# A change to a kernel

A Trainium2 kernel in raw Bass for eight cores. Each change is traced through the code before it is run; then its result is given, and at the end why.

## The inputs

From the reference program:

~~~python
kernel_name = 'mk_prb_d1_jaxref_1024_2ffdf8'
def setup_inputs(seed: int = 0):
    np.random.seed(seed)
    _w = jnp.asarray
    def _L0_attn_setup():
        import jax, jax.numpy as jnp
        import numpy as np
        D_MODEL = 1024
        D_STATE = 128
        D_CONV = 4
        EXPAND = 2
        HEADDIM = 64
        D_INNER = EXPAND * D_MODEL
        NHEADS = D_INNER // HEADDIM
        CONV_DIM = D_INNER + 2 * D_STATE
        D_IN_PROJ = 2 * D_INNER + 2 * D_STATE + NHEADS
        EPS = 1e-05
        B, L = (2, 4096)
        key = jax.random.key(seed)
        ks = jax.random.split(key, 8)
        return {'x': jax.random.normal(ks[0], (B, L, D_MODEL), dtype=jnp.float32), 'in_proj_w': jax.random.normal(ks[1], (D_MODEL, D_IN_PROJ), dtype=jnp.float32) * 0.02, 'conv_w': jax.random.normal(ks[2], (D_CONV, CONV_DIM), dtype=jnp.float32) * 0.2, 'conv_b': jnp.zeros((CONV_DIM,), dtype=jnp.float32), 'norm_w': jnp.ones((D_INNER,), dtype=jnp.float32), 'out_proj_w': jax.random.normal(ks[3], (D_INNER, D_MODEL), dtype=jnp.float32) * 0.02, 'dt_bias': jax.random.normal(ks[4], (NHEADS,), dtype=jnp.float32) * 0.1, 'A_log': jax.random.normal(ks[5], (NHEADS,), dtype=jnp.float32) * 0.1, 'D': jnp.ones((NHEADS,), dtype=jnp.float32)}
    _L0_attn_in = _L0_attn_setup()
    def _L0_ffn_setup():
        import jax, jax.numpy as jnp
        import numpy as np
        NUM_EXPERTS = 8
        TOP_K = 2
        N_EMBD = 1024
        B, T = (4, 2048)
        key = jax.random.key(seed)
        k_x, k_g, k_e = jax.random.split(key, 3)
        x = jax.random.normal(k_x, (B, T, N_EMBD), dtype=jnp.float32)
        scale = 1.0 / np.sqrt(N_EMBD)
        gate_w = jax.random.uniform(k_g, (NUM_EXPERTS, N_EMBD), dtype=jnp.float32, minval=-scale, maxval=scale)
        expert_w = jax.random.uniform(k_e, (NUM_EXPERTS, N_EMBD, N_EMBD), dtype=jnp.float32, minval=-scale, maxval=scale)
        return {'x': x, 'gate_w': gate_w, 'expert_w': expert_w}
    _L0_ffn_in = _L0_ffn_setup()
    _d = {
        "L0_attn_x": _L0_attn_in["x"],
        "L0_attn_in_proj_w": _L0_attn_in["in_proj_w"],
        "L0_attn_conv_w": _L0_attn_in["conv_w"],
        "L0_attn_conv_b": _L0_attn_in["conv_b"],
        "L0_attn_norm_w": _L0_attn_in["norm_w"],
        "L0_attn_out_proj_w": _L0_attn_in["out_proj_w"],
        "L0_attn_dt_bias": _L0_attn_in["dt_bias"],
        "L0_attn_A_log": _L0_attn_in["A_log"],
        "L0_attn_D": _L0_attn_in["D"],
        "L0_ffn_gate_w": _L0_ffn_in["gate_w"],
        "L0_ffn_expert_w": _L0_ffn_in["expert_w"],
    }
    _x0 = _d["L0_attn_x"]
    _d["L0_attn_x"] = jax.random.normal(jax.random.fold_in(jax.random.key(seed), 1), (8, 2048, 1024), dtype=_x0.dtype)
    del _x0
    return _d
~~~

## The kernel

This version passes the check below. Parts that the changes do not touch are left out, as marked.

~~~python
import numpy as np
import ml_dtypes
import concourse.bass as bass
import concourse.mybir as mybir
from concourse.bass_utils import run_bass_kernel_spmd
from contextlib import ExitStack
F32 = mybir.dt.float32
BF16 = mybir.dt.bfloat16
U32 = mybir.dt.uint32
I32 = mybir.dt.int32
BF = ml_dtypes.bfloat16
AF = mybir.ActivationFunctionType
# ... lines 13 to 15 left out
D = 1024
DI = 2048
NH = 32
HP = 64
NCH = 16
NK = 8
NE = 8
NSLOT = 39
EPS = 1e-5
NXC = 6
G_AFTER = [4, 7, 10, 13]
NXU = 36
NZU = 64
C_CW = 0
# ... lines 30 to 45 left out
B_ID = 0
B_LTS = 128
B_ONE = 256
# ... lines 49 to 51 left out
def unit(n):
    if n < 16:
# ... lines 54 to 60 stand in the diff
        self.of = {}
    def add(self, key):
        self.of[key] = self.n
        self.n += 1
def transpose_uses():
    r = Ring()
    for c in range(8):
        r.add(("xn", c))
    for n in range(NXU):
# ... lines 70 to 83 left out
def build_nc():
# ... lines 85 to 103 left out
    with ExitStack() as top:
        E = top.enter_context
        def sem(name):
            return E(nc.semaphore(name))
# ... lines 108 to 118 left out
        xn_act = sem("xn_act")
        xn_pool = sem("xn_pool")
        xn_tr = sem("xn_tr")
        xn_ev = sem("xn_ev")
        dl_mm = sem("dl_mm")
        dl_ev = sem("dl_ev")
        xh_mm = sem("xh_mm")
        halo = sem("halo")
        xb_ev = sem("xb_ev")
# ... lines 128 to 134 stand in the diff
        z_st = [sem("z_st%d" % i) for i in range(4)]
# ... lines 136 to 142 left out
        dec = sem("dec")
# ... lines 144 to 150 left out
        mhalf = sem("mhalf")
        xnd_st = sem("xnd_st")
        hot = sem("hot")
        ids_mm = sem("ids_mm")
        ids_ev = sem("ids_ev")
# ... lines 156 to 166 left out
        sz_ld = [sem("sz_ld%d" % i) for i in range(3)]
# ... lines 168 to 175 stand in the diff
        yb_ev = sem("yb_ev")
# ... lines 177 to 184 left out
        rms = sem("rms")
        o_mm = sem("o_mm")
        fin = sem("fin")
        out_st = [sem("out_st%d" % i) for i in range(NXC)]
        base = (nc.sbuf_base + 63) // 64 * 64
        def at(name, cols, dt, off):
            return nc.alloc_sbuf_tensor_at(name, [128, cols], dt, offset=off)
        o = base
        CF = at("CF", C_END, F32, o)
        o += C_END * 4 + 56
        o = (o + 63) // 64 * 64
        CB = at("CB", B_END, BF16, o)
# ... lines 197 to 215 left out
        SS = at("SS", NCH, F32, o)
# ... lines 217 to 224 stand in the diff
        o += 128
        RSTD = at("RSTD", NCH, F32, o)
        o += 64
        DVB = at("DVB", NH, BF16, o)
        o += 64
# ... lines 230 to 236 stand in the diff
        BFM = at("BFM", L, BF16, o)
# ... lines 238 to 240 left out
        BGO = o
        BTM = at("BTM", L, BF16, BGO)
        GT = at("GT", L, BF16, BGO + L * 2)
        SXF = [at("SXF%d" % i, D, BF16, BGO + i * 2048) for i in range(3)]
# ... lines 245 to 247 left out
        XNO = o
        XN = at("XN", NK * L, BF16, XNO)
        WOUT = at("WOUT", 16 * D, BF16, XNO)
# ... lines 251 to 262 left out
        DTR = at("DTR", 512, F32, room(0, 5))
# ... lines 264 to 267 left out
        LOG = at("LOG", 128, F32, r)
# ... lines 269 to 300 left out
        HOTP = [at("HOTP%d" % i, D, BF16, room(3, 5 + i)) for i in range(2)]
        HOTV = [at("HOTV%d" % i, 8 * 200, BF16, room(1 + i, 5))
                for i in range(2)]
# ... lines 304 to 309 stand in the diff
        p += 16384
        XB = [at("XB%d" % i, 1028, BF16, p + i * 2080) for i in range(2)]
        XTT = [at("XTT%d" % i, D, BF16, p + i * 2080) for i in range(2)]
        p += 2 * 2080
        ACC = [at("ACC%d" % i, D, F32, p + i * 4096) for i in range(2)]
        YST = [at("YST%d" % i, D, BF16, p + i * 4096) for i in range(2)]
# ... lines 316 to 323 left out
        def rooms(name, n, cols, dt, first=()):
            nonlocal w
            size = cols * (4 if dt == F32 else 2)
            made = []
            for i in range(n):
                if i < len(first):
                    made.append(at("%s%d" % (name, i), cols, dt, first[i]))
                else:
                    made.append(at("%s%d" % (name, i), cols, dt, w))
                    w += size
            return made
        SX = rooms("SX", 3, DI, BF16, SXO)
        SZ = rooms("SZ", 3, DI, BF16)
        DTX = rooms("DTX", 2, DI, BF16, [WZO, XSTO])
# ... lines 338 to 344 stand in the diff
        GG = rooms("GG", 2, DI, BF16)
        GTT = rooms("GTT", 2, DI, BF16)
        assert w <= WEO + 8 * 16384
        PA = E(nc.psum_tensor([128, 2048], F32))
        PT = E(nc.psum_tensor([128, 1024], F32))
        PZ = E(nc.psum_tensor([128, 1024], F32))
        PTB = PT[:].bitcast(BF16)
        ident = CB[:, B_ID:B_ID + 128]
        def v3(ap, a):
            return ap.rearrange("p (a b) -> p a b", a=a)
# ... lines 355 to 363 left out
        STORED = [n for n in range(NXU) if unit(n)[0] >= 2]
        sx_no = {n: i for i, n in enumerate(STORED)}
        def read_out(key):
# ... lines 367 to 373 left out
            if kind == "ids":
                return ids_ev, 2
# ... lines 376 to 379 left out
        def tp_wait(e, key):
            n = tp.of[key]
            if n >= 2:
                event, count = read_out(tp_order[n - 2])
# ... lines 384 to 396 stand in the diff
                            ).then_inc(x_ld[c], 16)
            def store_x(n):
                m = sx_no[n]
                ft, half = unit(n)
# ... lines 401 to 415 stand in the diff
                if c < 8:
                    e.wait_ge(xn_act, c + 1)
                elif c % 2:
                    e.wait_ge(xn_act, 8 + (c - 7) // 2)
                else:
                    e.wait_ge(xn_pool, (c - 6) // 2)
                e.dma_start(out=xnd[c * 128:(c + 1) * 128, :], in_=XNT[c][:]
                            ).then_inc(xnd_st, 16)
# ... lines 424 to 429 left out
            e.dma_start(out=CB[:, 128:], in_=d["cb"][:, 128:]
# ... lines 431 to 444 stand in the diff
                if kt == 0:
                    e.wait_ge(z_mm, NZU)
# ... lines 447 to 455 left out
            def chunk_x(c):
                b = c % 3
                if c == 2:
                    e.wait_ge(e_mm, NSLOT)
# ... lines 460 to 464 left out
            def chunk_z(c):
                b = c % 3
                if c == 0:
                    e.wait_ge(e_mm, NSLOT)
# ... lines 469 to 471 left out
            def chunk_res(c):
                b = c % NXC
                if c >= NXC:
                    e.wait_ge(out_st[b], 16 * (c // NXC))
                e.dma_start(out=XC[b][:], in_=d["x"][c * 128:(c + 1) * 128, :]
                            ).then_inc(xc_ld[b], 16)
            def chunk_out(c):
                b = c % NXC
                e.wait_ge(fin, c + 1)
                e.dma_start(out=out[c * 128:(c + 1) * 128, :], in_=XC[b][:]
                            ).then_inc(out_st[b], 16)
            def last_out():
                c = NCH - 1
                b = c % NXC
                for j in range(2):
                    sl = slice(j * 512, j * 512 + 512)
                    e.wait_ge(fin, NCH + j)
                    e.dma_start(out=out[c * 128:(c + 1) * 128, sl],
                                in_=XC[b][:, sl]).then_inc(out_st[b], 16)
# ... lines 491 to 515 left out
            for b in range(NXC):
                extra = 1 if b == (NCH - 1) % NXC else 0
                e.wait_ge(out_st[b], 16 * ((NCH - 1 - b) // NXC + 1 + extra))
        def prog_gpsimd(e):
            def proj_weights(ft):
                b, nth = wt_of(ft)
                if nth == 2:
                    e.wait_ge(xh_mm, 8 + b + 1)
                if nth == 3:
                    e.wait_ge(xh_mm, 16 + 2 * b + 2)
                e.dma_start(out=WT[b][:], in_=d["wx"][ft]
                            ).then_inc(wt_ld[b], 16)
            def z_weights(blk):
                if blk >= 2:
                    e.wait_ge(z_mm, 16 * (blk - 1))
                e.dma_start(out=WZ[blk % 2][:], in_=d["wz"][blk]
                            ).then_inc(wz_ld[blk % 2], 16)
            def expert_row(i, k):
                e.dma_start(out=WE[k][:, i * D:(i + 1) * D],
                            in_=d["we"][i][:, k * D:(k + 1) * D]
                            ).then_inc(we_ld, 16)
            def expert(i):
                for k in range(NK):
                    expert_row(i, k)
            def rstd_of(c):
                e.wait_ge(ln_st, c + 1)
                e.tensor_scalar(RSTD[:, c:c + 1], MV[:, 2 * c + 1:2 * c + 2],
                                EPS, None, ALU.add).then_inc(rstd, 1)
                e.wait_ge(rstd, 2 * c + 1)
                e.tensor_tensor(RSTD[:, c:c + 1], RSTD[:, c:c + 1], MHALF[:],
                                ALU.pow).then_inc(rstd, 1)
                e.wait_ge(rstd, 2 * c + 2)
            def shift_of(c):
                e.tensor_scalar(NB[:, c:c + 1], MV[:, 2 * c:2 * c + 1],
                                RSTD[:, c:c + 1], -1.0, ALU.mult, ALU.mult
                                ).then_inc(nbias, 1)
            def slot_in(s):
# ... lines 553 to 558 stand in the diff
                    out=XST[s % 3][:], out_offset=None, in_=xnd,
                    in_offset=bass.IndirectOffsetOnAxis(
                        ap=IDX[:, s:s + 1], axis=0)
                ).then_inc(xs_ld[s % 3], 16)
            e.dma_start(out=WDG[:], in_=d["wdg"]).then_inc(wdg_ld, 16)
            proj_weights(0)
# ... lines 565 to 579 stand in the diff
                shift_of(c + 1)
# ... lines 581 to 617 stand in the diff
                if c == 0:
# ... lines 619 to 625 stand in the diff
                        ap=PU1[:, c:c + 1], axis=0)).then_inc(y1_ld[b], 16)
            def add_second(c):
                b = c % NXC
                e.wait_ge(y1_ld[b], 16 * (c // NXC + 1))
                e.indirect_dma_start(
                    out=U[b][:], out_offset=None, in_=ysd,
                    in_offset=bass.IndirectOffsetOnAxis(
# ... lines 633 to 655 stand in the diff
                    e.wait_ge(xn_act, c + 1)
                elif c % 2:
                    e.wait_ge(xn_act, 8 + (c - 7) // 2)
                else:
                    e.wait_ge(xn_pool, (c - 6) // 2)
# ... lines 661 to 663 left out
                dst = tpb(("xn", c), True)
                for k in range(NK):
                    li = e.transpose(dst[:, k * 128:(k + 1) * 128],
                                     XNT[c][:, k * 128:(k + 1) * 128], ident)
                li.then_inc(xn_tr, 1)
            def dt_gate(c):
# ... lines 670 to 677 stand in the diff
                                  WDG[:, k * 40:(k + 1) * 40],
                                  start=(k == 0), stop=(k == NK - 1))
                li.then_inc(dl_mm, 1)
            def x_proj(n):
                ft, half = unit(n)
                b, nth = wt_of(ft)
# ... lines 684 to 691 left out
                for k, j in order:
                        if n == 0 and k == 0:
                            e.wait_ge(xn_ev, 4 * (j + 1))
                        li = e.matmul(
# ... lines 696 to 698 left out
                            XN[:, k * L + half * D + j * 512:
                               k * L + half * D + (j + 1) * 512],
                            start=(k == 0), stop=(k == NK - 1))
                li.then_inc(xh_mm, 1)
# ... lines 703 to 715 stand in the diff
                li.then_inc(z_mm, 1)
            def segments():
# ... lines 718 to 722 left out
                dst = tpb(("seg", 1))
                e.matmul(dst[:, 0:480], CF[:, C_MAFT:C_MAFT + 128],
# ... lines 725 to 728 left out
            def ranks():
# ... lines 730 to 732 left out
                dst = tpb(("rank", 0))
# ... lines 734 to 741 left out
                for c in range(NCH):
                    li = e.matmul(dst[:, 128:136], CB[:, B_ONE:B_ONE + 128],
                                  MSUM[:, c * 8:(c + 1) * 8],
                                  start=(c == 0), stop=(c == NCH - 1))
                li.then_inc(rank_mm, 1)
            def slot_ids(g):
                if g == 0:
                    tp_wait(e, ("ids", 0))
                dst = tpb(("ids", 0))[:, 0:200]
                e.wait_ge(hot, g + 1)
                for i in range(8):
                    li = e.matmul(dst, HOTP[g % 2][:, i * 128:(i + 1) * 128],
# ... lines 754 to 756 left out
                li.then_inc(ids_mm, 1)
# ... lines 758 to 761 left out
            for n in range(NXU):
                x_proj(n)
                if n < 8:
                    xn_transpose(8 + n)
# ... lines 766 to 782 stand in the diff
                for j in range(4):
                    c = 4 * q4 + j
                    li = e.matmul(dst[:, j * 128:(j + 1) * 128],
# ... lines 786 to 788 left out
                li.then_inc(g_mm, 1)
            def slot_transpose(s):
                e.wait_ge(xs_ld[s % 3], 16 * (s // 3 + 1))
                tp_wait(e, ("slot", s))
                dst = tpb(("slot", s), True)
                for k in range(NK):
                    li = e.transpose(dst[:, k * 128:(k + 1) * 128],
                                     XST[s % 3][:, k * 128:(k + 1) * 128],
                                     ident)
                li.then_inc(st_tr, 1)
            def slot_expert(s):
                if s == 0:
                    e.wait_ge(we_ld, 16 * NK * NE)
                if s < 2:
                    e.wait_ge(acc0, NXU - 1 + s)
# ... lines 804 to 811 left out
                for k in range(NK):
                    for j in range(2):
                        li = e.matmul(
# ... lines 815 to 823 left out
                e.free_register(held.lookup((first + 512) * 2).val)
# ... lines 825 to 831 stand in the diff
                if s + 1 < NSLOT:
# ... lines 833 to 836 left out
            def p_half(c, h):
                e.wait_ge(dtx, c + 1)
                if c == 0 and h == 0:
                    e.wait_ge(e_ev, NSLOT)
# ... lines 841 to 849 left out
                for j in range(2):
                    o_ = h * 1024 + j * 512
                    li = e.matmul(PA[:, j * 512:(j + 1) * 512],
# ... lines 853 to 855 left out
                li.then_inc(p_mm, 1)
            def y_half(c, h):
# ... lines 858 to 860 left out
                if c == 0 and h == 0:
                    e.wait_ge(dtx, 1)
                    e.wait_ge(e_ev, NSLOT - 1)
# ... lines 864 to 873 left out
                for j in range(2):
                    o_ = h * 1024 + j * 512
                    li = e.matmul(PA[:, 1024 + j * 512:1536 + j * 512],
# ... lines 877 to 879 left out
                li.then_inc(y_mm, 1)
            def y_transpose(c):
                e.wait_ge(gate, c + 1)
                if c == 0:
                    e.wait_ge(st_ev, NSLOT)
                else:
                    e.wait_ge(yt_ev, 2 * c)
                for k in range(16):
                    li = e.transpose(PTB[:, k * 128:(k + 1) * 128],
                                     GG[c % 2][:, k * 128:(k + 1) * 128],
                                     ident)
                    if k % 8 == 7:
                        li.then_inc(yt_tr, 1)
            def out_proj(c):
                if c == 0:
# ... lines 895 to 901 stand in the diff
                    order = [(k, j) for j in range(2) for k in range(16)]
# ... lines 903 to 923 stand in the diff
                    y_half(0, 0)
# ... lines 925 to 936 left out
        def prog_scalar(e):
            def normalise(c):
# ... lines 939 to 941 left out
                e.activation(XNT[c][:], XR[c][:], AF.Identity,
                             scale=RSTD[:, c:c + 1], bias=NB[:, c:c + 1]
                             ).then_inc(xn_act, 1)
            def xn_out(c):
                e.wait_ge(xn_tr, c + 1)
# ... lines 947 to 949 left out
            def x_out(n):
                ft, half = unit(n)
                b = n % 2
                ps = PA[:, b * 1024:(b + 1) * 1024]
                e.wait_ge(xh_mm, n + 1)
# ... lines 955 to 960 left out
                else:
                    e.wait_ge(halo, ft + 1)
                    e.copy(XB[b][:, 0:4], HALO[:, (1 + ft) * 4:(2 + ft) * 4])
                e.copy(XB[b][:, 4:1028], ps).then_inc(xb_ev, 1)
                if n >= 2:
                    e.wait_ge(silu, n - 1)
                e.activation(ACC[b][:], ps, AF.Identity,
                             scale=CF[:, C_CW + ft * 4:C_CW + ft * 4 + 1],
                             bias=CF[:, C_CB + ft:C_CB + ft + 1]
                             ).then_inc(acc0, 1)
# ... lines 971 to 978 stand in the diff
                e.wait_ge(z_mm, u + 1)
# ... lines 980 to 996 stand in the diff
                if c < 7:
# ... lines 998 to 1000 left out
            for n in range(NXU + 1):
                if n < 4:
                    normalise(9 + 2 * n)
                if n < NXU:
# ... lines 1005 to 1019 stand in the diff
                                 ).then_inc(dt_sp, 1)
# ... lines 1021 to 1025 left out
                if n == 11:
                    e.wait_ge(seg_mm, 1)
                    e.activation(EC[:], tpb(("seg", 0)), AF.Exp)
                    e.activation(E2[:], tpb(("seg", 0)), AF.Exp, scale=-1.0
                                 ).then_inc(seg_exp, 1)
# ... lines 1031 to 1038 stand in the diff
                             AF.Identity, scale=CF[:, C_NW + kt:C_NW + kt + 1]
                             ).then_inc(wo_cast, 1)
            def slot_t_out(s):
                e.wait_ge(st_tr, s + 1)
                if s < 2:
                    e.wait_ge(conv, NXU - 1 + s)
                else:
                    e.wait_ge(e_mm, s - 1)
# ... lines 1047 to 1053 stand in the diff
                    slot_t_out(s + 1)
                if 2 <= s < 18:
                    out_weight(s - 2)
            def y_out(c, h):
# ... lines 1058 to 1060 left out
                e.copy(YB[:, h * 1024:(h + 1) * 1024],
                       PA[:, 1024:2048]).then_inc(yb_ev, 1)
            def yt_out(c, h):
                e.wait_ge(yt_tr, 2 * c + h + 1)
                if c >= 2:
                    e.wait_ge(o_mm, c - 1)
                e.copy(GTT[c % 2][:, h * 1024:(h + 1) * 1024],
                       PTB[:, h * 1024:(h + 1) * 1024]).then_inc(yt_ev, 1)
            def square(c):
                e.wait_ge(gate, c + 1)
# ... lines 1071 to 1084 stand in the diff
                if c >= 1:
                    yt_out(c - 1, 0)
                if c < NCH:
# ... lines 1088 to 1094 stand in the diff
            def stats(c):
                e.wait_ge(x_ld[c], 16)
                e.drain()
                e.bn_stats(BST[:, 0:6], XR[c][:, 0:512])
                e.bn_stats(BST[:, 6:12], XR[c][:, 512:1024])
                e.drain()
                e.bn_aggr(MV[:, 2 * c:2 * c + 2], BST[:]).then_inc(ln_st, 1)
            def x_conv(n):
                ft, half = unit(n)
# ... lines 1104 to 1106 left out
                for t in range(1, 4):
                    if t > 1:
                        e.drain()
                    li = e.scalar_tensor_tensor(
# ... lines 1111 to 1113 left out
                li.then_inc(conv, 1)
            def first_of(m, mask):
                e.drain()
                e.tensor_tensor(v3(EQ[:], NCH), v3(m, NCH),
                                inner(MXP[:], NCH, 8), ALU.is_equal)
                e.drain()
                e.tensor_tensor(v3(PRI[:], NCH), v3(EQ[:], NCH),
                                mid(CF[:, C_IOTR:C_IOTR + 8], NCH, 8),
                                ALU.mult)
                e.drain()
                e.reduce_max(MXP[:], v3(PRI[:], NCH), axis=AX.X)
                e.drain()
                e.tensor_tensor(v3(mask, NCH), v3(PRI[:], NCH),
# ... lines 1127 to 1133 stand in the diff
                                mid(CF[:, C_DTB:C_DTB + NH], NCH, NH), ALU.add)
                e.drain()
                e.scalar_tensor_tensor(DTE[:], DTR[:], -1.0, DTR[:],
                                       ALU.mult, ALU.max).then_inc(dt_abs, 1)
            def top_two():
                e.reduce_max(TOP1[:], v3(LOG[:], NCH), axis=AX.X)
                e.drain()
                e.tensor_copy(MXP[:], TOP1[:])
                first_of(LOG[:], M1[:])
                e.scalar_tensor_tensor(LG2[:], M1[:], -3e38, LOG[:],
                                       ALU.mult, ALU.add)
                e.drain()
                e.reduce_max(TOP2[:], v3(LG2[:], NCH), axis=AX.X)
                e.drain()
# ... lines 1148 to 1153 left out
            def dt_second():
# ... lines 1155 to 1157 left out
                e.drain()
# ... lines 1159 to 1163 left out
                e.drain()
                e.reciprocal(W12[:, 0:16], TOP1[:])
                e.drain()
                e.tensor_tensor(W12[:, 16:32], DLT[:], W12[:, 0:16], ALU.mult)
                e.drain()
                e.tensor_copy(WHI[:], W12[:])
                e.drain()
                e.tensor_tensor(WRES[:], W12[:], WHI[:], ALU.subtract)
                e.drain()
                e.tensor_copy(WMID[:], WRES[:])
                e.drain()
# ... lines 1175 to 1219 left out
            def one_hot(g):
# ... lines 1221 to 1246 left out
                for i, part in enumerate((WHI, WMID, WLO)):
                    li = e.tensor_tensor(
                        hv[:, :, 80 + i * 40:120 + i * 40], v3(HIT[:], 8),
                        inner(part[:, i8], 8, 40), ALU.mult)
                li.then_inc(hot, 1)
            def ids_out():
# ... lines 1253 to 1256 left out
                e.drain()
# ... lines 1258 to 1260 left out
                e.drain()
                e.tensor_copy(IDX[:], IDF[:]).then_inc(ids_ev, 1)
                e.tensor_tensor(WSL[:], WSL[:], ps[:, 160:200], ALU.add
                                ).then_inc(ids_ev, 1)
# ... lines 1265 to 1268 left out
            for n in range(NXU):
# ... lines 1270 to 1284 left out
                if n == 13:
                    e.wait_ge(cb_ld, 16)
                    e.wait_ge(xnd_st, 16 * NCH)
# ... lines 1288 to 1290 left out
                    ids_out()
# ... lines 1292 to 1299 stand in the diff
                                v3(tpb(("g", q4)), 4),
                                mid(CB[:, B_MLE:B_MLE + 128], 4, 128),
                                ALU.mult).then_inc(g_ev, 1)
            def slot_out(s):
# ... lines 1304 to 1306 left out
                e.tensor_scalar(YST[s % 2][:],
                                PA[:, (s % 2) * 1024:(s % 2 + 1) * 1024],
                                WSL[:, s:s + 1], None, ALU.mult
                                ).then_inc(e_ev, 1)
            def decay_x(c):
# ... lines 1312 to 1315 left out
                if c == 1:
                    e.wait_ge(st_tr, NSLOT)
                if c >= 2:
                    e.wait_ge(y_mm, 2 * (c - 1))
                e.tensor_tensor(v3(DTX[c % 2][:], HP), v3(SX[b][:], HP),
                                mid(DTER[:, c * NH:(c + 1) * NH], HP, NH),
                                ALU.mult).then_inc(dtx, 1)
            def skip_x(c):
                if c == 1:
                    e.wait_ge(e_mm, NSLOT)
# ... lines 1326 to 1328 left out
            def state_new(c, h):
                e.wait_ge(p_mm, 2 * c + h + 1)
                sl = slice(h * 1024, (h + 1) * 1024)
                e.tensor_tensor(v3(S[(c + 1) % 2][:, sl], 32),
                                v3(PA[:, 0:1024], 32),
                                mid(WST[:, c * NH:(c + 1) * NH], 32, NH),
                                ALU.mult).then_inc(s_new, 1)
            def decay_y(c, h):
                e.wait_ge(yb_ev, 2 * c + h + 1)
                sl = slice(h * 1024, (h + 1) * 1024)
                e.tensor_tensor(v3(T1[:, sl], 32), v3(YB[:, sl], 32),
                                mid(EC[:, c * NH:(c + 1) * NH], 32, NH),
                                ALU.mult).then_inc(t1, 1)
            def gating(c):
                b = c % 3
                e.drain()
                e.tensor_tensor(T2[:], T1[:], XD[c % 2][:], ALU.add)
# ... lines 1346 to 1348 left out
                    e.wait_ge(yt_tr, 2 * (c - 1))
# ... lines 1350 to 1364 stand in the diff
                                           ).then_inc(fin, 1)
            for s in range(NSLOT):
# ... lines 1367 to 1373 left out
                    decay_x(1)
# ... lines 1375 to 1382 stand in the diff
                    state_new(c, 1)
# ... lines 1384 to 1386 left out
                if 2 <= c + 1 < NCH:
# ... lines 1388 to 1393 stand in the diff
            blk.scalar(prog_scalar)
# ... lines 1395 to 1467 left out
~~~

## The check

Each version is built for the chip and then run in the instruction-level simulator with its race detector on. The run must end, and the outputs must be finite and agree with the reference within bounds. A version can fail by a data race, a semaphore race, a deadlock, NaN or inf, wrong values, a read of memory that it has not written, or a refusal by the build. The simulator fills memory that was never written with NaN and refuses most reads of bytes that still belong to an earlier tile.

## Change 1, to the kernel above

~~~diff
--- before.py
+++ after.py
@@ -54,7 +54,7 @@
         return n % 8, n // 8
     return 8 + (n - 16) // 2, (n - 16) % 2
 def z_after(n):
-    return 2 * (n - 7) if n >= 8 else 0
+    return 6 + 2 * (n - 7) if n >= 8 else max(n - 1, 0)
 class Ring:
     def __init__(self):
         self.n = 0
@@ -128,7 +128,7 @@
         acc0 = sem("acc0")
         conv = sem("conv")
         silu = sem("silu")
-        sx_st = [sem("sx_st%d" % i) for i in range(3)]
+        sx_st = [sem("sx_st%d" % i) for i in range(4)]
         btm_ld = sem("btm_ld")
         z_mm = sem("z_mm")
         z_ev = sem("z_ev")
@@ -168,8 +168,8 @@
         xc_ld = [sem("xc_ld%d" % i) for i in range(NXC)]
         y1_ld = [sem("y1_ld%d" % i) for i in range(NXC)]
         y2_add = [sem("y2_add%d" % i) for i in range(NXC)]
-        iroot = sem("iroot")
-        u_ev = sem("u_ev")
+        o_ev = sem("o_ev")
+        u_sum = sem("u_sum")
         dtx = sem("dtx")
         xd = sem("xd")
         y_mm = sem("y_mm")
@@ -217,8 +217,6 @@
         o += 64
         RMS = at("RMS", NCH, F32, o)
         o += 64
-        ROOT = at("ROOT", NCH, F32, o)
-        o += 64
         BST = at("BST", 12, F32, o)
         o += 64
         MV = at("MV", 2 * NCH, F32, o)
@@ -230,7 +228,6 @@
         NB = at("NB", NCH, F32, o)
         o += 64
         MHALF = at("MHALF", 1, F32, o)
-        HALF = at("HALF", 1, F32, o + 32)
         o += 64
         HALO = at("HALO", 19 * 4, BF16, o)
         o += 192
@@ -304,6 +301,7 @@
         p = o
         XSTO = p
         XST = [at("XST%d" % i, D, BF16, p + i * 2048) for i in range(3)]
+        SXF.append(at("SXF3", D, BF16, p + 4096))
         p += 3 * 2048
         WZO = p
         WZ = [at("WZ%d" % i, NK * 512, BF16, p + i * 8192) for i in range(2)]
@@ -338,7 +336,6 @@
         XD = rooms("XD", 2, DI, BF16, [WZO + 4096])
         XC = rooms("XC", NXC, D, F32)
         U = rooms("U", NXC, D, BF16)
-        UR = rooms("UR", 2, D, BF16)
         S = rooms("S", 2, DI, BF16)
         YB, T1, T2, SQJ = [rooms(n, 1, DI, BF16)[0]
                            for n in ("YB", "T1", "T2", "SQJ")]
@@ -384,13 +381,15 @@
                 e.wait_ge(event, count)
         def wt_of(ft):
             return ft % 8, ft // 8 + 1
+        def z_bank(u):
+            return u % 2 if u >= 6 else 0
         def silu_out(n):
             ft, half = unit(n)
             if ft == 0:
                 return BFM[:, half * D:(half + 1) * D]
             if ft == 1:
                 return CFM[:, half * D:(half + 1) * D]
-            return SXF[sx_no[n] % 3][:]
+            return SXF[sx_no[n] % 4][:]
         def prog_sync(e):
             def tokens(c):
                 e.dma_start(out=XR[c][:], in_=d["x"][c * 128:(c + 1) * 128, :]
@@ -401,15 +400,15 @@
                 e.wait_ge(silu, n + 1)
                 e.dma_start(out=sxd[(ft - 2) * 128:(ft - 1) * 128,
                                     half * D:(half + 1) * D],
-                            in_=SXF[m % 3][:]).then_inc(sx_st[m % 3], 16)
+                            in_=SXF[m % 4][:]).then_inc(sx_st[m % 4], 16)
             def store_z(u):
                 blk, c = u // 16, u % 16
                 e.wait_ge(z_ev, u + 1)
                 e.dma_start(out=szd[c, :, blk * 512:(blk + 1) * 512],
                             in_=ZST[u % 4][:]).then_inc(z_st[u % 4], 16)
             def all_stored():
-                for i in range(3):
-                    e.wait_ge(sx_st[i], 16 * (11 if i < 2 else 10))
+                for i in range(4):
+                    e.wait_ge(sx_st[i], 16 * 8)
                 for i in range(4):
                     e.wait_ge(z_st[i], 16 * 16)
             def store_tokens(c):
@@ -431,14 +430,16 @@
                         ).then_inc(cb_ld, 16)
             for c in range(8, NCH):
                 tokens(c)
-            for c in range(NCH):
+            for c in range(10):
                 store_tokens(c)
             for n in range(NXU + 1):
+                if n < 6:
+                    store_tokens(10 + n)
                 if n >= 1 and n - 1 in sx_no:
                     store_x(n - 1)
-                if 8 <= n < NXU:
-                    store_z(z_after(n - 1))
-                    store_z(z_after(n - 1) + 1)
+                if n < NXU:
+                    for u in range(z_after(n - 1), z_after(n)):
+                        store_z(u)
             for u in range(z_after(NXU - 1), NZU):
                 store_z(u)
             def out_weights(kt):
@@ -553,6 +554,8 @@
                 if s == 0:
                     e.wait_ge(ids_ev, 2)
                     e.wait_ge(xnd_st, 16 * NCH)
+                if s == 2:
+                    e.wait_ge(sx_st[3], 16 * 8)
                 if s >= 3:
                     e.wait_ge(st_tr, s - 2)
                 e.indirect_dma_start(
@@ -565,15 +568,17 @@
             proj_weights(1)
             e.memset(HALO[:], 0.0).then_inc(zero, 1)
             e.memset(MHALF[:], -0.5).then_inc(mhalf, 1)
-            e.memset(HALF[:], 0.5).then_inc(mhalf, 1)
-            e.wait_ge(mhalf, 2)
+            e.wait_ge(mhalf, 1)
             for c in range(8):
                 rstd_of(c)
                 shift_of(c)
-                if c >= 4:
+                if c == 4 or c == 5:
                     proj_weights(c - 2)
-            proj_weights(6)
-            proj_weights(7)
+                if c == 6:
+                    z_weights(0)
+                if c == 7:
+                    proj_weights(4)
+            proj_weights(5)
             for c in range(8, NCH, 2):
                 rstd_of(c)
                 rstd_of(c + 1)
@@ -581,37 +586,44 @@
                 e.tensor_scalar(XNT[c][:], XR[c][:], MV[:, 2 * c:2 * c + 1],
                                 RSTD[:, c:c + 1], ALU.subtract, ALU.mult
                                 ).then_inc(xn_pool, 1)
-            z_weights(0)
-            z_weights(1)
-            e.wait_ge(xn_act, 12)
-            e.wait_ge(xn_pool, 4)
-            expert(0)
-            proj_weights(8)
-            proj_weights(9)
-            expert(1)
-            proj_weights(10)
-            proj_weights(11)
-            expert(2)
-            proj_weights(12)
-            proj_weights(13)
-            expert(3)
-            proj_weights(14)
-            proj_weights(15)
-            e.wait_ge(xn_tr, NCH)
-            e.wait_ge(xnd_st, 16 * NCH)
-            expert(7)
-            z_weights(2)
-            proj_weights(16)
-            proj_weights(17)
-            e.wait_ge(dec, 1)
-            e.wait_ge(ids_ev, 2)
-            expert(5)
-            z_weights(3)
-            for ft in range(10, 18):
-                e.wait_ge(xh_mm, 2 * ft + 2)
-                expert_row(4, ft % 8)
-                expert_row(6, ft % 8)
-            for s in range(NSLOT):
+                if c < 12:
+                    proj_weights(6 + (c - 8) // 2)
+            for n in range(4, NXU + 1):
+                e.wait_ge(xh_mm, n)
+                if 9 <= n <= 16:
+                    proj_weights(n - 1)
+                if n == 10:
+                    z_weights(1)
+                if n == 17:
+                    z_weights(2)
+                if n == 18 or n == 20:
+                    proj_weights(7 + n // 2)
+                if n == 25:
+                    z_weights(3)
+                if n == 4:
+                    e.wait_ge(xn_act, 8)
+                if n == 12:
+                    e.wait_ge(xn_act, 12)
+                    e.wait_ge(xn_pool, 4)
+                if n == 20:
+                    e.wait_ge(xn_tr, NCH)
+                    e.wait_ge(xnd_st, 16 * NCH)
+                if n == 24:
+                    e.wait_ge(dec, 1)
+                    e.wait_ge(ids_ev, 2)
+                if n < 28:
+                    i = (0, 1, 2, 3, 7, 5)[(n - 4) // 4]
+                    expert_row(i, (n - 4) % 4 * 2)
+                    expert_row(i, (n - 4) % 4 * 2 + 1)
+                if n == 34:
+                    slot_in(0)
+                    slot_in(1)
+                if n >= 22 and n % 2 == 0:
+                    if n == 22:
+                        e.wait_ge(ids_ev, 2)
+                    expert_row(4, (n // 2 - 1) % 8)
+                    expert_row(6, (n // 2 - 1) % 8)
+            for s in range(2, NSLOT):
                 slot_in(s)
             def fetch_first(c):
                 b = c % NXC
@@ -619,7 +631,7 @@
                     e.wait_ge(ys_st[0], 16 * 20)
                     e.wait_ge(ys_st[1], 16 * 19)
                 if c >= NXC:
-                    e.wait_ge(u_ev, c - NXC + 1)
+                    e.wait_ge(fin, c - NXC + 1)
                 e.indirect_dma_start(
                     out=U[b][:], out_offset=None, in_=ysd,
                     in_offset=bass.IndirectOffsetOnAxis(
@@ -633,23 +645,19 @@
                         ap=PU2[:, c:c + 1], axis=0),
                     compute_op=ALU.add).then_inc(y2_add[b], 16)
             fetch_first(0)
+            fetch_first(1)
             add_second(0)
-            fetch_first(1)
-            add_second(1)
-            fetch_first(2)
             for c in range(NCH):
                 e.wait_ge(ssq, c + 1)
-                e.tensor_scalar(ROOT[:, c:c + 1], SS[:, c:c + 1], EPS, None,
+                e.tensor_scalar(RMS[:, c:c + 1], SS[:, c:c + 1], EPS, None,
                                 ALU.add).then_inc(ms_eps, 1)
                 e.wait_ge(ms_eps, c + 1)
-                e.tensor_tensor(RMS[:, c:c + 1], ROOT[:, c:c + 1], MHALF[:],
+                e.tensor_tensor(RMS[:, c:c + 1], RMS[:, c:c + 1], MHALF[:],
                                 ALU.pow).then_inc(rms, 1)
-                e.tensor_tensor(ROOT[:, c:c + 1], ROOT[:, c:c + 1], HALF[:],
-                                ALU.pow).then_inc(iroot, 1)
-                if c + 3 < NCH:
-                    fetch_first(c + 3)
                 if c + 2 < NCH:
-                    add_second(c + 2)
+                    fetch_first(c + 2)
+                if c + 1 < NCH:
+                    add_second(c + 1)
         def prog_tensor(e):
             def xn_transpose(c):
                 if c < 8:
@@ -670,8 +678,9 @@
                 e.wait_ge(xn_ev, c + 1)
                 if c == 0:
                     e.wait_ge(wdg_ld, 16)
-                dst = PZ[:, (c // 8) * 512 + (c % 8) * 40:
-                         (c // 8) * 512 + (c % 8) * 40 + 40]
+                if c == 8:
+                    e.wait_ge(dl_ev, 1)
+                dst = PZ[:, 512 + (c % 8) * 40:552 + (c % 8) * 40]
                 for k in range(NK):
                     li = e.matmul(dst, XN[:, k * L + c * 128:
                                           k * L + (c + 1) * 128],
@@ -703,13 +712,16 @@
             def z_proj(u):
                 blk, c = u // 16, u % 16
                 e.wait_ge(wz_ld[blk % 2], 16 * (blk // 2 + 1))
-                if u == 0:
-                    e.wait_ge(dl_ev, 1)
-                if u >= 2:
+                if 1 <= u <= 6:
+                    e.wait_ge(z_ev, u)
+                if u == 7:
+                    e.wait_ge(dl_ev, 2)
+                if u >= 8:
                     e.wait_ge(z_ev, u - 1)
+                b = z_bank(u)
                 for k in range(NK):
                     li = e.matmul(
-                        PZ[:, (u % 2) * 512:(u % 2 + 1) * 512],
+                        PZ[:, b * 512:(b + 1) * 512],
                         XN[:, k * L + c * 128:k * L + (c + 1) * 128],
                         WZ[blk % 2][:, k * 512:(k + 1) * 512],
                         start=(k == 0), stop=(k == NK - 1))
@@ -766,17 +778,14 @@
                     dt_gate(7 + n)
                 if n == 7:
                     dt_gate(15)
-                if n >= 8:
-                    z_proj(z_after(n - 1))
-                    z_proj(z_after(n - 1) + 1)
+                for u in range(z_after(n - 1), z_after(n)):
+                    z_proj(u)
                 if n == 11:
                     segments()
                 if n == 12:
                     ranks()
                 if 15 <= n < 19:
                     slot_ids(n - 15)
-            for u in range(z_after(NXU - 1), NZU - 4):
-                z_proj(u)
             def products(q4):
                 tp_wait(e, ("g", q4))
                 dst = tpb(("g", q4))
@@ -825,7 +834,7 @@
                 e.free_register(reg)
                 li.then_inc(e_mm, 1)
             slot_transpose(0)
-            for u in range(NZU - 4, NZU):
+            for u in range(z_after(NXU - 1), NZU):
                 z_proj(u)
             e.wait_ge(route, 1)
             for s in range(NSLOT):
@@ -895,7 +904,7 @@
                     e.wait_ge(z_ev, NZU)
                     e.wait_ge(wo_cast, 16)
                 else:
-                    e.wait_ge(fin, c)
+                    e.wait_ge(o_ev, c)
                 if c < NCH - 1:
                     order = [(k, j) for k in range(16) for j in range(2)]
                 else:
@@ -903,21 +912,14 @@
                 for k, j in order:
                     if k % 8 == 0 and j == 0:
                         e.wait_ge(yt_ev, 2 * c + k // 8 + 1)
-                    e.matmul(PZ[:, j * 512:(j + 1) * 512],
-                             GTT[c % 2][:, k * 128:(k + 1) * 128],
-                             WOUT[:, k * D + j * 512:k * D + (j + 1) * 512],
-                             start=(k == 0), stop=False)
+                    li = e.matmul(PZ[:, j * 512:(j + 1) * 512],
+                                  GTT[c % 2][:, k * 128:(k + 1) * 128],
+                                  WOUT[:, k * D + j * 512:
+                                       k * D + (j + 1) * 512],
+                                  start=(k == 0), stop=(k == 15))
                     if c == NCH - 1 and k == 15:
-                        e.wait_ge(u_ev, c + 1)
-                        e.matmul(PZ[:, j * 512:(j + 1) * 512], ident,
-                                 UR[c % 2][:, j * 512:(j + 1) * 512],
-                                 start=False, stop=True).then_inc(o_mm, 1)
+                        li.then_inc(o_mm, 1)
                 if c < NCH - 1:
-                    e.wait_ge(u_ev, c + 1)
-                    for j in range(2):
-                        li = e.matmul(PZ[:, j * 512:(j + 1) * 512], ident,
-                                      UR[c % 2][:, j * 512:(j + 1) * 512],
-                                      start=False, stop=True)
                     li.then_inc(o_mm, 1)
             for c in range(NCH + 1):
                 if c == 0:
@@ -971,8 +973,8 @@
             def x_silu(n):
                 e.wait_ge(conv, n + 1)
                 m = sx_no.get(n, 0)
-                if m >= 3:
-                    e.wait_ge(sx_st[m % 3], 16 * (m // 3))
+                if m >= 4:
+                    e.wait_ge(sx_st[m % 4], 16 * (m // 4))
                 e.activation(silu_out(n), ACC[n % 2][:], AF.Silu
                              ).then_inc(silu, 1)
             def z_out(u):
@@ -980,17 +982,16 @@
                 if u >= 4:
                     e.wait_ge(z_st[u % 4], 16 * (u // 4))
                 e.activation(ZST[u % 4][:],
-                             PZ[:, (u % 2) * 512:(u % 2 + 1) * 512], AF.Silu
+                             PZ[:, z_bank(u) * 512:(z_bank(u) + 1) * 512],
+                             AF.Silu
                              ).then_inc(z_ev, 1)
-            def dt_out():
-                e.wait_ge(dl_mm, NCH)
-                for h in range(2):
-                    src = v3(PZ[:, h * 512:h * 512 + 320], 8)
-                    e.copy(v3(DTR[:], NCH)[:, h * 8:(h + 1) * 8, :],
-                           src[:, :, 0:32])
-                    li = e.copy(v3(LOG[:], NCH)[:, h * 8:(h + 1) * 8, :],
-                                src[:, :, 32:40])
-                li.then_inc(dl_ev, 1)
+            def dt_out(h):
+                e.wait_ge(dl_mm, 8 * (h + 1))
+                src = v3(PZ[:, 512:832], 8)
+                e.copy(v3(DTR[:], NCH)[:, h * 8:(h + 1) * 8, :],
+                       src[:, :, 0:32])
+                e.copy(v3(LOG[:], NCH)[:, h * 8:(h + 1) * 8, :],
+                       src[:, :, 32:40]).then_inc(dl_ev, 1)
             e.wait_ge(zero, 1)
             normalise(0)
             for c in range(8):
@@ -1005,15 +1006,17 @@
                     x_out(n)
                 if n < 8:
                     xn_out(8 + n)
+                if n == 0:
+                    dt_out(0)
                 if n >= 1:
                     x_silu(n - 1)
                 if n == 7:
                     e.activation(ANEG[:], CF[:, C_ALOG:C_ALOG + NH], AF.Exp
                                  ).then_inc(a_neg, 1)
-                    dt_out()
-                if 8 <= n < NXU:
-                    z_out(z_after(n - 1))
-                    z_out(z_after(n - 1) + 1)
+                    dt_out(1)
+                if n < NXU:
+                    for u in range(z_after(n - 1), z_after(n)):
+                        z_out(u)
                 if n == 8:
                     e.wait_ge(dt_abs, 1)
                     e.activation(DTE[:], DTE[:], AF.Exp, scale=-1.0
@@ -1031,8 +1034,6 @@
                     e.wait_ge(seg_mm, 2)
                     e.activation(WST[:, 0:480], tpb(("seg", 1))[:, 0:480],
                                  AF.Exp).then_inc(wst_ev, 1)
-            for u in range(z_after(NXU - 1), NZU - 4):
-                z_out(u)
             def out_weight(kt):
                 e.wait_ge(wo_ld[kt % 2], 16 * (kt // 2 + 1))
                 e.activation(WOUT[:, kt * D:(kt + 1) * D], WOS[kt % 2][:],
@@ -1047,7 +1048,7 @@
                 e.copy(XTT[s % 2][:], tpb(("slot", s), True)
                        ).then_inc(st_ev, 1)
             slot_t_out(0)
-            for u in range(NZU - 4, NZU):
+            for u in range(z_after(NXU - 1), NZU):
                 z_out(u)
             for s in range(NSLOT):
                 if s + 1 < NSLOT:
@@ -1071,14 +1072,6 @@
                 e.activation(SQJ[:], GG[c % 2][:], AF.Square,
                              scale=float(DI ** -0.5),
                              accum_out=SS[:, c:c + 1]).then_inc(ssq, 1)
-            def unscaled(c):
-                b = c % NXC
-                e.wait_ge(iroot, c + 1)
-                e.wait_ge(y2_add[b], 16 * (c // NXC + 1))
-                if c >= 2:
-                    e.wait_ge(o_mm, c - 1)
-                e.activation(UR[c % 2][:], U[b][:], AF.Identity,
-                             scale=ROOT[:, c:c + 1]).then_inc(u_ev, 1)
             for c in range(NCH + 1):
                 if c < NCH:
                     y_out(c, 0)
@@ -1088,7 +1081,6 @@
                     y_out(c, 1)
                 if c >= 1:
                     yt_out(c - 1, 1)
-                    unscaled(c - 1)
                 if c < NCH:
                     square(c)
         def prog_vector(e):
@@ -1127,7 +1119,7 @@
                                 inner(MXP[:], NCH, 8), ALU.is_equal)
                 e.drain()
             def dt_first():
-                e.wait_ge(dl_ev, 1)
+                e.wait_ge(dl_ev, 2)
                 e.wait_ge(a_neg, 1)
                 e.tensor_scalar_mul(ANEG[:], ANEG[:], -1.0)
                 e.tensor_tensor(v3(DTR[:], NCH), v3(DTR[:], NCH),
@@ -1292,8 +1284,8 @@
             def products_out(q4):
                 e.wait_ge(g_mm, q4 + 1)
                 if q4 == 0:
-                    for i in range(3):
-                        e.wait_ge(sx_st[i], 16 * (11 if i < 2 else 10))
+                    for i in range(4):
+                        e.wait_ge(sx_st[i], 16 * 8)
                     for i in range(4):
                         e.wait_ge(z_st[i], 16 * 16)
                 e.tensor_tensor(v3(GT[:, q4 * 512:(q4 + 1) * 512], 4),
@@ -1350,15 +1342,29 @@
                 e.drain()
                 e.tensor_tensor(GG[c % 2][:], T2[:], SZ[b][:], ALU.mult
                                 ).then_inc(gate, 1)
-            def finish(c):
+            def residual(c):
                 b = c % NXC
                 e.wait_ge(rms, c + 1)
                 e.wait_ge(xc_ld[b], 16 * (c // NXC + 1))
-                for j in range(2 if c == NCH - 1 else 1):
+                e.wait_ge(o_mm, c + 1)
+                e.scalar_tensor_tensor(XC[b][:], PZ[:], RMS[:, c:c + 1],
+                                       XC[b][:], ALU.mult, ALU.add
+                                       ).then_inc(o_ev, 1)
+            def expert_sum(c):
+                b = c % NXC
+                e.wait_ge(xc_ld[b], 16 * (c // NXC + 1))
+                e.wait_ge(y2_add[b], 16 * (c // NXC + 1))
+                e.drain()
+                e.tensor_tensor(XC[b][:], U[b][:], XC[b][:], ALU.add
+                                ).then_inc(u_sum if c == NCH - 1 else fin, 1)
+            def last_residual():
+                c = NCH - 1
+                b = c % NXC
+                e.wait_ge(rms, c + 1)
+                e.drain()
+                for j in range(2):
                     sl = slice(j * 512, j * 512 + 512)
-                    if c < NCH - 1:
-                        sl = slice(0, D)
-                    e.wait_ge(o_mm, c + 1 + j)
+                    e.wait_ge(o_mm, NCH + j)
                     e.scalar_tensor_tensor(XC[b][:, sl], PZ[:, sl],
                                            RMS[:, c:c + 1], XC[b][:, sl],
                                            ALU.mult, ALU.add
@@ -1375,8 +1381,8 @@
             for c in range(NCH + 2):
                 if c < NCH - 1:
                     state_new(c, 0)
-                if c >= 2:
-                    finish(c - 2)
+                if 2 <= c <= NCH:
+                    residual(c - 2)
                 if c < NCH:
                     decay_y(c, 0)
                 if c < NCH - 1:
@@ -1388,6 +1394,12 @@
                     decay_x(c + 1)
                 if c + 1 < NCH:
                     skip_x(c + 1)
+                if 2 <= c <= NCH:
+                    expert_sum(c - 2)
+                if c == NCH:
+                    expert_sum(NCH - 1)
+                if c == NCH + 1:
+                    last_residual()
         with nc.Block() as blk:
             blk.tensor(prog_tensor)
             blk.vector(prog_vector)
~~~

### Trace

1. The hunks, in order.
- `z_after`: z units now start at n=2; the old form gave 2 units per n from n=8.
- `sx_st` becomes 4 semaphores. `SXF3` is added on XST2's bytes, and `silu_out`, `store_x`, `x_silu`, `all_stored` and `products_out` go modulo 4.
- `iroot`, `u_ev`, ROOT, HALF and UR go; `o_ev` and `u_sum` come.
- `z_bank`: u<6 uses PZ bank 0 only. `dt_gate` and `dt_out` use bank 1 only, in two halves.
- SP: token stores 10..15 move into the n loop, and z stores follow `z_after`.
- Pool: weights, expert rows and slots 0, 1 are reissued under `xh_mm`; the fetch distance changes.
- PE: new waits in `z_proj`; `out_proj` loses the UR matmul and waits `o_ev`.
- ACT: `dt_out(h)`; `unscaled` goes.
- DVE: `finish` is split into `residual`, `expert_sum` and `last_residual`.

2. z counts. z_after(1)=0, (2)=1, (7)=6, (8)=8, (35)=62. So n=2..7 each do one unit (u=0..5), n=8 does 6 and 7, n=35 does 60 and 61, and the tail does 62 and 63. At n=0, `z_after(-1)` is 0. PE, ACT and SP share these ranges, and all 64 units occur once.

3. PZ banks. Is each z unit ordered after the last reader of its bank? u=0 takes bank 0, which dt no longer touches. For u=1..6, `e.wait_ge(z_ev, u)` means u-1 has been read out. u=7 is the first z in bank 1 and waits `dl_ev` 2. u=8 (bank 0) waits z_ev 7, so unit 6 is out; u=9 (bank 1) waits 8, so unit 7 is out. Closed.

4. dt gate. PE runs `dt_gate(7 + n)` straight after `xn_transpose(8 + n)`, so gate 7 is at n=0 and gate 8 at n=1. Gate 8 reuses columns 512..552 and waits dl_ev 1. ACT's `dt_out(0)` at n=0 waits dl_mm 8, which gate 7 supplies, and gate 7 needs only xn_ev 8. `dt_out(1)` at ACT n=7 waits dl_mm 16, given by gate 15 at PE n=7 before z_proj(5). The increment sits on the second copy, and ACT's queue is strict FIFO. Each gate opens with `start`, which clears the bank's bits, but earlier groups there are complete, so their data stays (the Trainium skill's PSUM page: bits, not data). DVE's `dt_first` waits 2. No cycle.

5. XN for early z. Units 0..5 read token chunks 0..5; x_proj(0) has already waited `4 * (j + 1)` up to 8. Units 8 and up run at n>=9, after dt_gate(15) waited xn_ev 16. Unit 0 needs wz_ld[0] at 16: `z_weights(0)` is issued at Pool c=6.

6. ZST and SP. z_out(4) at ACT n=6 waits z_st[0]=16 from SP n=2, whose earlier waits are xn_act and xn_pool counts for tokens up to 12. store_tokens(15) at SP n=5 needs xn_act 12, reached by normalise(15) at ACT n=3. x_silu(6), m=4, needs store_x(2) at SP n=3. SP trails ACT by fewer trips than the buffers allow.

7. SXF3 over XST2. There are 32 stored units, eight per buffer, so 16*8 fits all four waits. XST2 is first written by slot_in(2), behind `e.wait_ge(sx_st[3], 16 * 8)`. slot_in(0) and slot_in(1), issued at n=34, write XSTO..+4096 only, below SXF3 at p+4096. Closed.

8. Pool weights. Before the loop: 2, 3, z0, 4, 5, then 6 and 7 at c=8 and 10. In the loop, n=9..16 gives 8..15; ft=8 needs xh_mm 9 and ft=15 needs 16. n=18 and 20 give 16 and 17, needing 18 and 20. z_weights(1) at n=10 serves u=16 at PE n=13. z_weights(2) at n=17 needs z_mm 16, met at PE n=12, and serves u=32 at n=21. z_weights(3) at n=25 needs 32, met at n=20, and serves u=48 at n=29. It sits behind ids_ev 2 and dec at Pool n=22 and 24. PE's slot_ids run at n=15..18; the trip at which DVE calls `ids_out` is left out, but its inputs are complete by then.

9. Expert rows. n=4..27 gives 24*2=48 rows over experts 0,1,2,3,7,5. Even n=22..36 gives 8*2 rows of 4 and 6 at k=2,3,...,1, matching old xh_mm 2*ft+2 with ft=10..17. The total of 64 meets `16 * NK * NE`. Do experts 0 and 1, now behind only `xn_act` 8, overwrite live XR? The XR placement is left out. The old order puts 0..3 behind all XR reads; the new split fits XR 0..7 in places 0 and 1 and XR 8..15 in 2 and 3. This rests on unseen lines. Expert 7 keeps xn_tr and xnd_st, 5 keeps dec and ids_ev, and 4 and 6 keep ids_ev at n=22.

10. Tail accumulation. `out_proj(c)` starts at k=0 and stops at k=15. For c<15 o_mm rises once, on the last matmul; c=15 raises it after each j, to 16 and 17. The Trainium skill's TensorE page states that matmuls complete in program order. out_proj(c) waits o_ev c, from residual(c-1). DVE runs residual(0..14) at trips 2..16, so out_proj(15)'s wait of 15 is met. The removed wait on fin is replaced by o_ev, which does follow the PZ read.

11. XC and U. residual(c) writes XC; `expert_sum(c)` drains, then adds U after y2_add. At trip 16 expert_sum(14) raises fin to 15; expert_sum(15) raises only u_sum. At trip 17 last_residual drains and raises fin to 16 and 17, which is what `last_out` waits. The sum is x + U + RMS*PZ in either order. residual has one PSUM input; expert_sum reads bf16 and fp32 from SBUF, which is legal.

12. Pool tail. fetch 0 and 1, add 0; then trip c fetches c+2 and adds c+1, up to fetch 15 at c=13 and add 15 at c=14. fetch_first(c) waits fin c-5, so expert_sum(c-6), the last reader of U[c%6], is done. expert_sum(c-2) needs add_second(c-2) from Pool trip c-3, behind ssq c-2 and fin c-6: earlier DVE trips. No cycle there. RMS in place is ordered by ms_eps, then rms. `mhalf` 1 matches the one remaining memset.

13. Does the later fin stall SP? fin(c-2) now follows decay_x(c+1) in the same DVE trip. A stall would need SP to issue chunk_out(c-2) before chunk_x(c+1); that SP loop is left out. The three SX buffers permit loading ahead, so nothing printed shows the stall.

14. Space shrinks: UR (4096 bytes) and ROOT go, and SXF3 aliases. S, YB and later rooms move inside the WE area; p_half waits `e_ev` NSLOT, and PE reaches y_half after its last slot_expert. Closed.

15. No fault follows from the printed lines. The riskiest new access is SXF3 on XST2, closed by the sx_st[3] wait; next is bank 1 shared by both dt halves and u=7, closed by dl_ev 1 and 2. Remaining doubt lies in the unseen XR placement and the SP tail order. The forecast is a pass.

Verdict before the run: it passes the check (chance of passing: 85 in 100).

### Result

The version passed the check.

## Why change 1 passed

A near version failed with a data race:

~~~text
RaceCondition: Single-core race (core 0)
WRITE(XST0_160) without proper synchronization with prior op READ(XST0_160) which is PE instruction #2276, but this WRITE is only synchronized with PE instructions through #2259. The current op is SDMA packets on SWDGE queue 0 (qPoolDynamic) engines 0,1,2,3,4,5,6,7,8,9,10,11,12,13,14,15 (#126 on engine 0).
Prior Instruction I-4300 :  PE Matmult out=[dt.bfloat16@PT_211_set:[[2048, 128], [1, 128]]] in=[dt.bfloat16@CB_44_set:[[640, 128], [1, 128]], dt.bfloat16@XST0_160_set:[[1024, 128], [1, 128]]] start_tensor_calc=True stop_tensor_calc=True is_transpose=True tile_size=(128, 128) tile_position=(0, 0) 
[cut]
~~~

From that version to this one:

~~~diff
--- before.py
+++ after.py
@@ -626,6 +626,4 @@
             for s in range(2, NSLOT):
                 slot_in(s)
-            for s in range(NSLOT):
-                slot_in(s)
             def fetch_first(c):
                 b = c % NXC
~~~

Each XST buffer is refilled every third slot, so every gather must follow the transposes that read the previous contents. In this version `slot_in(0)` and `slot_in(1)` run at `n == 34` and `for s in range(2, NSLOT)` issues 2 to 38, so all 39 slots are gathered once. For `s >= 3`, `e.wait_ge(st_tr, s - 2)` means slot s-3, the previous user of the buffer, has been transposed. Slots 0 to 2 need no such wait, being first users; `e.wait_ge(sx_st[3], 16 * 8)` covers SXF3's bytes under XST2.

The near version left the old `for s in range(NSLOT)` after the new loop. Its second `slot_in(0)` has only the `ids_ev` and `xnd_st` waits, both already met. Pool's latest `st_tr` wait was 36, from s=38, which covers slots up to 35. XST0 then still holds slot 36, so the write races with its transposes. The message agrees: a SWDGE WRITE of XST0 against a PE transpose READ #2276, synchronised only through #2259. That #2276 belongs to slot 36 is likely; the message gives no slot. The rule is in the code: the first-use exemption holds only if each slot is issued once.

On a chip. No chip run of this version is shown, and a pass in the simulator leaves that open.

The trace in hindsight. The forecast was right. Step 7 came nearest: it closed SXF3 on XST2 and saw that slots 0 and 1 stay below p+4096. The trace never counted the gathers (2 + 37 = 39) nor quoted the `st_tr` wait, the risk that the near version hit. Step 9 passed over that the `n == 22` rows of experts 4 and 6 now precede the `dec` wait at `n == 24`. Step 9's XR split and step 13's SP order rested on left-out lines; the pass settles both for the simulator, as it does step 8's unseen `ids_out` trip.

To carry over. When the first trips of a gather loop are hoisted ahead of it, count that every index is still issued exactly once: a trip exempt from the reuse wait because it comes first races if it is issued again with nothing that orders it after the buffer's last readers.
